# Causal depthwise convolution, argmax-routed expert matmuls and residual add

A Trainium2 kernel in raw Bass, and a series of changes to it. Each change is traced through the code, then its result is given.

The kernel convolves four groups of two sequences, chunk by chunk of 128 channels. The tensor engine handles some taps through diagonal matrices, ACT seeds `y_t` with the bias (and with tap 7 in the chunks without tensor-engine taps), and the vector engine adds the remaining taps in an interleaved order counted by `taps_done`. Each finished chunk is transposed into `turn_ps`, copied by ACT into `stage` and stored to `y_dram`, while router logits build up in PSUM bank 4. Routing then places the tokens in slots of 128 per expert, and GpSimd gathers the rows, which are turned, split into high and low halves, multiplied by the expert weights, added to `x` and scattered to `out`. Hand-placed semaphores order all engines and DMAs.

## The reference

~~~python
import numpy as np
import jax
import jax.numpy as jnp
def _softmax(x, axis=-1):
    return jax.nn.softmax(x, axis=axis)
def _gelu(x):
    return jax.nn.gelu(x, approximate=True)
def _silu(x):
    return jax.nn.silu(x)
def _sigmoid(x):
    return jax.nn.sigmoid(x)
def _layernorm(x, axis=-1, eps=1e-05):
    m = jnp.mean(x, axis=axis, keepdims=True)
    v = jnp.var(x, axis=axis, keepdims=True)
    return (x - m) / jnp.sqrt(v + eps)
def _scatter_add(tgt, idx, src, axis=0):
    return tgt.at[idx].add(src)
def _segment_sum(src, seg, n):
    return jax.ops.segment_sum(src, seg, n)
kernel_name = 'mk_adaln_ffn_d1_seqx_r2_c54201'
def setup_inputs(seed: int=0):
    np.random.seed(seed)
    _w = jnp.asarray
    def _rec_inputs():
        import jax
        import jax.numpy as jnp
        _rk = jax.random.key(seed)
        x = -0.000125 + 0.9999 * jax.random.normal(jax.random.fold_in(_rk, 1), (8, 512, 1024), jnp.float32)
        _lenS = 512 - jax.random.randint(jax.random.fold_in(_rk, 7), (8,), 0, max(1, 512 // 4) + 1, jnp.int32)
        _lenS2 = 512 - jax.random.randint(jax.random.fold_in(_rk, 8), (8,), 0, max(1, 512 // 4) + 1, jnp.int32)
        cond_2048 = 0.000782532 + 0.100527 * jax.random.normal(jax.random.fold_in(_rk, 11), (8, 1024), jnp.float32)
        return (x, cond_2048)
    x, cond_2048 = _rec_inputs()
    def _L0_cond_setup():
        import jax, jax.numpy as jnp
        import numpy as np
        key = jax.random.key(seed)
        k1, k2, k3 = jax.random.split(key, 3)
        B, L, D, K = (4, 2048, 1024, 4)
        x = jax.random.normal(k1, (B, L, D), dtype=jnp.float32)
        w = jax.random.normal(k2, (K, 1, D), dtype=jnp.float32) * 0.1
        b = jax.random.normal(k3, (D,), dtype=jnp.float32) * 0.1
        return {'x': x, 'w': w, 'b': b}
    _L0_cond_all = _L0_cond_setup()
    _L0_cond_in = {k: v for k, v in _L0_cond_all.items() if k in ('b',)}
    del _L0_cond_all
    def _L0_ffn_setup():
        import jax, jax.numpy as jnp
        import numpy as np
        B, S, H, E = (2, 2048, 1024, 8)
        key = jax.random.key(seed)
        k1, k2, k3 = jax.random.split(key, 3)
        x = jax.random.normal(k1, (B, S, H), dtype=jnp.float32)
        w_router = jax.random.normal(k2, (E, H), dtype=jnp.float32) * (1.0 / np.sqrt(H))
        w_experts = jax.random.normal(k3, (E, H, H), dtype=jnp.float32) * (1.0 / np.sqrt(H))
        return {'x': x, 'w_router': w_router, 'w_experts': w_experts}
    _L0_ffn_all = _L0_ffn_setup()
    _L0_ffn_in = {k: v for k, v in _L0_ffn_all.items() if k in ('w_router', 'w_experts')}
    del _L0_ffn_all
    return {'x': x, 'cond_2048': cond_2048, 'L0_cond_b': _L0_cond_in['b'], 'L0_ffn_w_router': _L0_ffn_in['w_router'], 'L0_ffn_w_experts': _L0_ffn_in['w_experts']}
def reference(x, cond_2048, L0_cond_b, L0_ffn_w_router, L0_ffn_w_experts):
    import jax
    import jax.numpy as jnp
    def _L0_cond_ref(x, w, b):
        import jax, jax.numpy as jnp
        import numpy as np
        K = w.shape[0]
        D = x.shape[-1]
        y = jax.lax.conv_general_dilated(x, w, window_strides=(1,), padding=[(K - 1, 0)], feature_group_count=D, dimension_numbers=('NWC', 'WIO', 'NWC'))
        return y + b
    def _L0_ffn_ref(x, w_router, w_experts):
        import jax, jax.numpy as jnp
        import numpy as np
        B, S, H, E = (2, 2048, 1024, 8)
        logits = jnp.einsum('bsh,eh->bse', x, w_router)
        idx = jnp.argmax(logits, axis=-1)
        all_out = jnp.einsum('bsh,efh->bsef', x, w_experts)
        out = jnp.take_along_axis(all_out, idx[:, :, None, None], axis=2)[:, :, 0, :]
        return out
    x = x + _L0_ffn_ref(_L0_cond_ref(x, cond_2048[:, None, :], L0_cond_b), L0_ffn_w_router, L0_ffn_w_experts)
    return x
_drawn_inputs = setup_inputs
def setup_inputs(seed=0):
    import zlib
    import numpy as np
    out = dict(_drawn_inputs(seed))
    spreads = {}
    factors = {}
    for name, (base, spread) in spreads.items():
        noise = np.random.default_rng([zlib.crc32(name.encode()), seed]).standard_normal(out[name].shape)
        drawn = base * np.exp(spread * noise) if base else spread * noise
        out[name] = jnp.asarray(drawn.astype(out[name].dtype))
    for name, factor in factors.items():
        out[name] = (out[name] * factor).astype(out[name].dtype)
    return out
~~~

## The kernel

This version passes the check below.

~~~python
from contextlib import ExitStack
import numpy as np
import concourse.bass as bass
from concourse import mybir
ALU = mybir.AluOpType
ACT = mybir.ActivationFunctionType
AX = mybir.AxisListType
F32 = mybir.dt.float32
F32R = mybir.dt.float32r
BF16 = mybir.dt.bfloat16
I32 = mybir.dt.int32
U32 = mybir.dt.uint32
P = 128
BATCH, SEQ, H, TAPS, EXPERTS = 8, 512, 1024, 8, 8
TOKENS = BATCH * SEQ
HC = H // P
TILES = TOKENS // P
PAD = TAPS - 1
HALF = 512
GROUP = 2
GROUPS = BATCH // GROUP
TPG = GROUP * SEQ // P
MOST_SLOTS = (TOKENS + EXPERTS * (P - 1)) // P
RING = 2
ROUNDS = -(-MOST_SLOTS // RING)
SLOTS = ROUNDS * RING + 1
HI, LO = 0, 1
WBUFS = 2
RAW = HC
W_SIZE = 2 * HC * H
PE_COUNT = [0, 0, 4, 5, 0, 0, 4, 5]
PE_TAPS = [list(range(n)) for n in PE_COUNT]
ACT_TAP = TAPS - 1
DVE_TAPS = [[k for k in range(TAPS) if k >= n and (n or k != ACT_TAP)] for n in PE_COUNT]
PE_CHUNKS = [c for c in range(HC) if PE_COUNT[c]]
N_PE = len(PE_CHUNKS)
assert N_PE % 2 == 0
DIAG = {ck: n for n, ck in enumerate((c, k) for c in range(HC) for k in PE_TAPS[c])}
LAG = 4
C_IDENT, C_BEFORE, C_ONES, C_IOTA = 0, P, 2 * P, 3 * P
C_FIRST = 4 * P
C_SLOT = C_FIRST + EXPERTS
C_TILE = C_SLOT + SLOTS
C_ROW = C_TILE + TILES
C_SPLIT = C_ROW + 1
C_CARRY = C_SPLIT + TILES
N_CONST = C_CARRY + EXPERTS * TILES
def shape_constants():
    c = np.zeros((P, N_CONST), np.float32)
    c[:, C_IDENT:C_IDENT + P] = np.eye(P)
    c[:, C_BEFORE:C_BEFORE + P] = np.triu(np.ones((P, P)), 1)
    c[:, C_ONES:C_ONES + P] = 1.0
    c[:, C_IOTA:C_IOTA + P] = np.arange(P)
    c[:, C_FIRST:C_FIRST + EXPERTS] = EXPERTS - np.arange(EXPERTS)
    c[:, C_SLOT:C_SLOT + SLOTS] = np.arange(SLOTS)
    c[:, C_TILE:C_TILE + TILES] = np.arange(TILES) + 1
    c[:, C_ROW] = np.arange(P)
    c[:, C_SPLIT:C_SPLIT + TILES] = P * np.arange(TILES)
    c[:, C_CARRY:C_CARRY + EXPERTS * TILES] = (np.arange(EXPERTS * TILES) % TILES > 0)
    return c
def dve_schedule():
    lanes = [[(c, k) for c in range(n, HC, 2) for k in DVE_TAPS[c]] for n in range(2)]
    order, last, done = [], {}, {}
    for n in range(max(map(len, lanes))):
        for lane in lanes:
            if n < len(lane):
                c, k = lane[n]
                order.append((c, k, last.get(c)))
                last[c] = len(order) - 1
                done[c] = len(order)
    return order, done
DVE_ORDER, DVE_DONE = dve_schedule()
DVE_PER_GROUP = len(DVE_ORDER)
def build(nc, x_t, x_rows, conv_w, conv_b, router, experts, consts, out):
    ctx = ExitStack()
    with ctx:
        def sb(name, shape, dt=F32):
            return ctx.enter_context(nc.sbuf_tensor(name, shape, dt))
        def sem(name):
            return ctx.enter_context(nc.semaphore(name))
        y_dram = nc.dram_tensor("y_dram", [TOKENS, H], F32, kind="Internal").ap()
        x_size, y_size = HC * GROUP * (PAD + SEQ), HC * GROUP * SEQ
        w_at = -(-nc.sbuf_base // 32) * 32
        w_all = sb("w_all", [P, max(WBUFS * W_SIZE, (WBUFS - 1) * W_SIZE + x_size + y_size)], F32R)
        assert nc.sbuf_base >= w_at + 4 * WBUFS * W_SIZE
        conv_at = w_at + 4 * (WBUFS - 1) * W_SIZE
        x_sb = nc.alloc_sbuf_tensor_at("x_sb", [P, HC, GROUP, PAD + SEQ], F32, offset=conv_at)
        y_t = nc.alloc_sbuf_tensor_at("y_t", [P, HC, GROUP, SEQ], F32, offset=conv_at + 4 * x_size)
        w_raw = sb("w_raw", [P, RAW, H])
        rows = sb("rows", [P, 2 * RING, H])
        y_row, x_row = rows[:, 0:RING, :], rows[:, RING:2 * RING, :]
        stage = [rows[:, 2 * n:2 * n + 2, :].rearrange("p a n -> p (a n)").rearrange("p (j n) -> p j n", j=TPG)
                 for n in range(2)]
        ys_at = -(-nc.sbuf_base // 32) * 32
        ys = sb("ys", [P, 2, RING, HC, P], F32R)
        assert len(DIAG) * P <= 2 * RING * HC * P and nc.sbuf_base >= ys_at + 4 * 2 * RING * HC * P
        diag = nc.alloc_sbuf_tensor_at("diag", [P, len(DIAG), P], F32, offset=ys_at)
        cst = sb("cst", [P, N_CONST])
        taps = sb("taps", [P, HC, TAPS])
        bias = sb("bias", [P, HC])
        wr = sb("wr", [P, HC, EXPERTS])
        logits = sb("logits", [P, TILES, EXPERTS])
        top = sb("top", [P, TILES])
        pick = sb("pick", [P, TILES, EXPERTS])
        place = sb("place", [P, EXPERTS, TILES])
        chosen = sb("chosen", [P, TILES, EXPERTS], BF16)
        before = sb("before", [P, 2 * P], BF16)
        scan = sb("scan", [P, EXPERTS, TILES])
        small = sb("small", [P, 6, EXPERTS])
        many = sb("many", [P, EXPERTS, TILES])
        pos = sb("pos", [P, TILES])
        pos_i = sb("pos_i", [P, 3, TILES], I32)
        slot_cmp = sb("slot_cmp", [P, SLOTS, EXPERTS])
        slot_f = sb("slot_f", [P, SLOTS])
        slot_expert = sb("slot_expert", [P, SLOTS], I32)
        slot_first = sb("slot_first", [P, SLOTS], I32)
        ids = sb("ids", [P, 4, SLOTS])
        ids_i = sb("ids_i", [P, SLOTS], I32)
        idx = sb("idx", [P, 2, RING], I32)
        last_round = sb("last_round", [P, 3], I32)
        full_rounds = sb("full_rounds", [P, 1], I32)
        w_sb = w_all[:, 0:WBUFS * W_SIZE]
        ident = cst[:, C_IDENT:C_IDENT + P]
        x_flat = x_sb[:, :, :, :].rearrange("p c b s -> p (c b s)")
        nA, nB = TILES * P // 2, TILES * SLOTS
        row_hot = x_flat[:, 0:nA].bitcast(BF16).rearrange("p (t r) -> p t r", t=TILES)
        slot_hot = x_flat[:, nA:nA + nB].bitcast(BF16).rearrange("p (t s) -> p t s", t=TILES)
        slot_eq = x_flat[:, nA + nB:nA + 2 * nB].rearrange("p (t s) -> p t s", t=TILES)
        ps = ctx.enter_context(nc.psum_tensor("ps", [P, 8, HALF], F32))
        conv_ps = [ps[:, 2 * n:2 * n + 2, :] for n in range(2)]
        logit_ps = ps[:, 4, 0:TILES * EXPERTS].rearrange("p (t e) -> p t e", t=TILES)
        rank_ps = ps[:, 0, 0:EXPERTS * TILES]
        total_ps = ps[:, 1, 0:EXPERTS * TILES]
        ids_ps = ps[:, 2, 0:2 * SLOTS]
        turn_ps = [ps[:, 6 + h, :] for h in range(2)]
        turn_both = ps[:, 6:8, :].rearrange("p a n -> p (a n)")
        out_ps = [ps[:, 2 * k:2 * k + 2, :].rearrange("p a n -> p (a n)") for k in range(RING)]
        taps_in = sem("taps_in")
        bias_in = sem("bias_in")
        ident_in = sem("ident_in")
        const_in = sem("const_in")
        router_in = sem("router_in")
        before_ready = sem("before_ready")
        diag_ready = sem("diag_ready")
        pads_zero = sem("pads_zero")
        x_in = [sem(f"x_in{c}") for c in range(HC)]
        conv_mm = sem("conv_mm")
        conv_seed = sem("conv_seed")
        taps_done = sem("taps_done")
        turned = sem("turned")
        turn_copied = sem("turn_copied")
        logit_done = sem("logit_done")
        y_out = [sem(f"y_out{n}") for n in range(2)]
        route_step = sem("route_step")
        chosen_ready = sem("chosen_ready")
        ranked = sem("ranked")
        slot_known = sem("slot_known")
        hot_ready = sem("hot_ready")
        row_hot_ready = sem("row_hot_ready")
        ids_done = sem("ids_done")
        slots_ready = sem("slots_ready")
        ids_ready = sem("ids_ready")
        raw_in = [sem(f"raw_in{n}") for n in range(RAW)]
        w_hi = sem("w_hi")
        w_split = sem("w_split")
        idx_ready = sem("idx_ready")
        dma_allowed = sem("dma_allowed")
        y_got = [sem(f"y_got{n}") for n in range(RING)]
        x_got = [sem(f"x_got{n}") for n in range(RING)]
        ys_turned = sem("ys_turned")
        ys_hi = sem("ys_hi")
        ys_lo = sem("ys_lo")
        gemm_done = sem("gemm_done")
        res_done = sem("res_done")
        row_out = [sem(f"row_out{n}") for n in range(RING)]
        block = ctx.enter_context(nc.Block())
        TURN_LATE = 2
        HOT = 8
        LOW_FIRST = 4
        HIGH_SECOND = 4
        def pe_units(g, c):
            return g * N_PE + sum(m <= c for m in PE_CHUNKS)
        @block.sync
        def _(sp):
            def load_x(g, c):
                src = x_t[g, c] if isinstance(g, int) else x_t[bass.ds(g, 1), c].rearrange("g p b s -> (g p) b s")
                sp.dma_start(x_sb[:, c, :, PAD:], src).then_inc(x_in[c], 16)
            def load_raw(e, c, first):
                if not first:
                    sp.wait_ge(w_split, e * HC + (c + 1 - RAW))
                src = (experts[e, :, c, :] if isinstance(e, int)
                       else experts[bass.ds(e, 1), :, c, :].rearrange("e p f -> (e p) f"))
                sp.dma_start(w_raw[:, c % RAW, :], src).then_inc(raw_in[c % RAW], 16)
            def store_y(g, m):
                sp.wait_ge(turn_copied, (g * HC + 2 * m + 2) * 2)
                sp.dma_start(y_dram[bass.ds(g * (TPG * P), TPG * P), 2 * m * P:(2 * m + 2) * P]
                             .rearrange("(j p) n -> p j n", p=P), stage[m % 2]).then_inc(y_out[m % 2], 16)
            sp.dma_start(taps[:, :, :], conv_w).then_inc(taps_in, 16)
            load_x(0, 0)
            sp.dma_start(bias[:, :], conv_b).then_inc(bias_in, 16)
            load_x(0, 1)
            sp.dma_start(ident, consts[:, C_IDENT:C_IDENT + P]).then_inc(ident_in, 16)
            load_x(0, PE_CHUNKS[0])
            sp.dma_start(wr[:, :, :], router).then_inc(router_in, 16)
            for c in range(2, HC):
                if c != PE_CHUNKS[0]:
                    load_x(0, c)
            sp.dma_start(cst[:, P:], consts[:, P:]).then_inc(const_in, 16)
            for c in range(HC):
                load_raw(0, c, True)
            with sp.Fori(0, GROUPS - 1) as g:
                for c in range(HC):
                    sp.wait_ge(taps_done, g * DVE_PER_GROUP + DVE_DONE[c])
                    load_x(g + 1, c)
                    if c % 2 == 1 and c > 2:
                        store_y(g, (c - 3) // 2)
                store_y(g, HC // 2 - 1)
            for m in range(HC // 2):
                store_y(GROUPS - 1, m)
            with sp.Fori(1, EXPERTS) as e:
                for c in range(HC):
                    load_raw(e, c, False)
        @block.scalar
        def _(act):
            act.wait_ge(pads_zero, 1)
            nc.scalar.activation(top[:, 0:PAD], x_sb[:, 0, 0, 0:PAD], ACT.Identity)
            act.wait_ge(taps_in, 16)
            act.wait_ge(bias_in, 16)
            def seed(g, c, first):
                if not first:
                    act.wait_ge(turned, ((g - 1) * HC + c + 1) * 2)
                if PE_COUNT[c]:
                    act.wait_ge(conv_mm, pe_units(g, c))
                    nc.scalar.activation(y_t[:, c, :, :], conv_ps[PE_CHUNKS.index(c) % 2], ACT.Identity,
                                         bias=bias[:, c:c + 1]).then_inc(conv_seed, 1)
                else:
                    act.wait_ge(x_in[c], (g + 1) * 16)
                    nc.scalar.activation(y_t[:, c, :, :], x_sb[:, c, :, ACT_TAP:ACT_TAP + SEQ], ACT.Identity,
                                         bias=bias[:, c:c + 1], scale=taps[:, c, ACT_TAP:ACT_TAP + 1]).then_inc(conv_seed, 1)
            def copy_out(g, c, first):
                for h in range(2):
                    act.wait_ge(turned, (g * HC + c) * 2 + h + 1)
                    if c % 2 == 0 and h == 0 and not (first and c < 4):
                        act.wait_ge(y_out[c // 2 % 2], g * 32 + c // 4 * 16)
                    nc.scalar.copy(stage[c // 2 % 2][:, 4 * h:4 * h + 4, c % 2 * P:(c % 2 + 1) * P],
                                   turn_ps[h].rearrange("p (j n) -> p j n", j=TPG // 2)).then_inc(turn_copied, 1)
            def high(e, buf, c):
                act.wait_ge(raw_in[c % RAW], (e * (HC // RAW) + (c // RAW + 1)) * 16)
                nc.scalar.copy(w_sb[:, bass.ds(buf * W_SIZE + c * H, H)], w_raw[:, c % RAW, :]).then_inc(w_hi, 1)
            for c in range(HC):
                seed(0, c, True)
                if c >= LAG:
                    copy_out(0, c - LAG, True)
            with act.Fori(1, GROUPS) as g:
                for c in range(HC):
                    seed(g, c, False)
                    copy_out(g - (c < LAG), (c - LAG) % HC, False)
            for c in range(HC):
                high(0, 0, c)
            for c in range(LAG, HC):
                copy_out(GROUPS - 1, c, False)
            act.wait_ge(ids_ready, 1)
            for c in range(HIGH_SECOND):
                high(1, 1, c)
            act.wait_ge(slots_ready, 1)
            def slot(i, k, first):
                t = i * RING + k
                act.wait_ge(ys_turned, t + 1)
                if not first:
                    act.wait_ge(gemm_done, i * RING + (k + 1 - RING))
                nc.scalar.copy(ys[:, HI, k, :, :].rearrange("p c s -> p (c s)"), turn_both).then_inc(ys_hi, 1)
                if first and k == 0:
                    for c in range(HIGH_SECOND, HC):
                        high(1, 1, c)
                if first:
                    return
                new = act.value_load(slot_first[0:1, bass.ds(t - 1, 1)], min_val=0, max_val=1)
                with act.If(new == 1):
                    e = act.value_load(slot_expert[0:1, bass.ds(t - 1, 1)], min_val=1, max_val=EXPERTS - 2)
                    act.wait_ge(gemm_done, t - 1)
                    for c in range(HC):
                        high(e + 1, (e + 1) % WBUFS, c)
            for k in range(RING):
                slot(0, k, True)
            last = act.value_load(last_round[0:1, 2:3], min_val=0, max_val=ROUNDS - 1)
            with act.Fori(1, ROUNDS) as i:
                with act.If(i < last + 1):
                    for k in range(RING):
                        slot(i, k, False)
        @block.vector
        def _(dve):
            nc.vector.memset(x_sb[:, :, :, 0:PAD], 0.0).then_inc(pads_zero, 1)
            dve.wait_ge(taps_in, 16)
            dve.wait_ge(pads_zero, 1)
            with dve.Fori(0, GROUPS) as g:
                for c, k, before in DVE_ORDER:
                    if before is None:
                        dve.wait_ge(x_in[c], (g + 1) * 16)
                        dve.wait_ge(conv_seed, g * HC + c + 1)
                    else:
                        dve.wait_ge(taps_done, g * DVE_PER_GROUP + before + 1)
                    y = y_t[:, c, :, :]
                    nc.vector.scalar_tensor_tensor(out=y, in0=x_sb[:, c, :, k:k + SEQ], scalar=taps[:, c, k:k + 1],
                                                   in1=y, op0=ALU.mult, op1=ALU.add).then_inc(taps_done, 1)
            def low(e, buf, c):
                dve.wait_ge(w_hi, e * HC + c + 1)
                nc.vector.tensor_tensor(w_sb[:, bass.ds(buf * W_SIZE + (HC + c) * H, H)], w_raw[:, c % RAW, :],
                                        w_sb[:, bass.ds(buf * W_SIZE + c * H, H)].bitcast(F32), ALU.subtract
                                        ).then_inc(w_split, 1)
            for c in range(LOW_FIRST):
                low(0, 0, c)
            steps = [0]
            def step(ins):
                steps[0] += 1
                ins.then_inc(route_step, 1)
                dve.wait_ge(route_step, steps[0])
            def per_token(a):
                return a.unsqueeze(2).to_broadcast([P, TILES, EXPERTS])
            def per_tile(a):
                return a.unsqueeze(1).to_broadcast([P, TILES, EXPERTS])
            dve.wait_ge(logit_done, GROUPS * HC)
            dve.wait_ge(const_in, 16)
            step(nc.vector.tensor_copy(logits[:, :, :], logit_ps))
            step(nc.vector.tensor_reduce(top[:, :], logits[:, :, :], AX.X, ALU.max))
            step(nc.vector.tensor_tensor(pick[:, :, :], logits[:, :, :], per_token(top[:, :]), ALU.is_equal))
            step(nc.vector.tensor_tensor(pick[:, :, :], pick[:, :, :], per_tile(cst[:, C_FIRST:C_FIRST + EXPERTS]), ALU.mult))
            step(nc.vector.tensor_reduce(top[:, :], pick[:, :, :], AX.X, ALU.max))
            step(nc.vector.tensor_scalar(top[:, :], top[:, :], 1.0, None, ALU.max))
            nc.vector.tensor_tensor(chosen[:, :, :], per_token(top[:, :]), per_tile(cst[:, C_FIRST:C_FIRST + EXPERTS]),
                                    ALU.is_equal).then_inc(chosen_ready, 1)
            dve.wait_ge(ranked, 1)
            flat = scan[:, :, :].rearrange("p e t -> p (e t)")
            step(nc.vector.tensor_tensor_scan(flat, cst[:, C_CARRY:C_CARRY + EXPERTS * TILES], total_ps, 0.0, ALU.mult, ALU.add))
            step(nc.vector.tensor_tensor(many[:, :, :], scan[:, :, TILES - 1].unsqueeze(2).to_broadcast([P, EXPERTS, TILES]),
                                         cst[:, C_SPLIT:C_SPLIT + TILES].unsqueeze(1).to_broadcast([P, EXPERTS, TILES]),
                                         ALU.is_gt))
            step(nc.vector.tensor_reduce(small[:, 2, :], many[:, :, :], AX.X, ALU.add))
            step(nc.vector.tensor_scalar(small[:, 2, :], small[:, 2, :], 1.0, None, ALU.max))
            end, start = small[:, 0, :], small[:, 3, :]
            step(nc.vector.tensor_tensor_scan(end, cst[:, C_ONES:C_ONES + EXPERTS], small[:, 2, :], 0.0, ALU.mult, ALU.add))
            step(nc.vector.tensor_tensor(start, end, small[:, 2, :], ALU.subtract))
            step(nc.vector.scalar_tensor_tensor(out=place[:, :, :], in0=start.unsqueeze(2).to_broadcast([P, EXPERTS, TILES]),
                                                scalar=float(P), in1=scan[:, :, :], op0=ALU.mult, op1=ALU.add))
            step(nc.vector.tensor_tensor(place[:, :, :].rearrange("p e t -> p (e t)"), rank_ps,
                                         place[:, :, :].rearrange("p e t -> p (e t)"), ALU.add))
            step(nc.vector.tensor_tensor(pick[:, :, :], place[:, :, :].rearrange("p e t -> p t e"), chosen[:, :, :], ALU.mult))
            step(nc.vector.tensor_reduce(pos[:, :], pick[:, :, :], AX.X, ALU.add))
            step(nc.vector.tensor_copy(pos_i[:, 0, :], pos[:, :]))
            step(nc.vector.tensor_scalar(pos_i[:, 1, :], pos_i[:, 0, :], P - 1, None, ALU.bitwise_and))
            step(nc.vector.tensor_scalar(pos_i[:, 2, :], pos_i[:, 0, :], 7, None, ALU.logical_shift_right))
            nc.vector.tensor_tensor(slot_eq, pos_i[:, 2, :].unsqueeze(2).to_broadcast([P, TILES, SLOTS]),
                                    cst[:, C_SLOT:C_SLOT + SLOTS].unsqueeze(1).to_broadcast([P, TILES, SLOTS]),
                                    ALU.is_equal).then_inc(slot_known, 1)
            dve.wait_ge(slot_known, 1)
            nc.vector.tensor_scalar(slot_hot[:, :, 0:SLOTS], slot_eq, cst[:, C_ROW:C_ROW + 1], None, ALU.mult
                                    ).then_inc(hot_ready, 1)
            for t in range(0, TILES, HOT):
                nc.vector.tensor_tensor(row_hot[:, t:t + HOT, :], pos_i[:, 1, t:t + HOT].unsqueeze(2).to_broadcast([P, HOT, P]),
                                        cst[:, C_IOTA:C_IOTA + P].unsqueeze(1).to_broadcast([P, HOT, P]), ALU.is_equal
                                        ).then_inc(row_hot_ready, 1)
            low(0, 0, LOW_FIRST)
            dve.wait_ge(ids_done, 1)
            step(nc.vector.tensor_copy(ids[:, 0:2, :].rearrange("p a s -> p (a s)"), ids_ps))
            step(nc.vector.tensor_scalar(ids[:, 2, :], ids[:, 1, :], 0.5, float(2 * TOKENS), ALU.is_lt, ALU.mult))
            step(nc.vector.scalar_tensor_tensor(out=ids[:, 3, :], in0=ids[:, 1, :], scalar=float(P), in1=ids[:, 0, :],
                                                op0=ALU.mult, op1=ALU.add))
            nc.vector.scalar_tensor_tensor(out=ids_i[:, :], in0=ids[:, 3, :], scalar=float(-P), in1=ids[:, 2, :],
                                           op0=ALU.add, op1=ALU.add).then_inc(ids_ready, 1)
            def per_slot(a, n):
                return a.unsqueeze(1).to_broadcast([P, SLOTS, n])
            def slots(n):
                return cst[:, C_SLOT:C_SLOT + SLOTS].unsqueeze(2).to_broadcast([P, SLOTS, n])
            step(nc.vector.tensor_tensor(slot_cmp[:, :, :], slots(EXPERTS), per_slot(end, EXPERTS), ALU.is_ge))
            step(nc.vector.tensor_reduce(slot_f[:, :], slot_cmp[:, :, :], AX.X, ALU.add))
            step(nc.vector.tensor_scalar(slot_expert[:, :], slot_f[:, :], float(EXPERTS - 1), None, ALU.min))
            step(nc.vector.tensor_tensor(slot_cmp[:, :, 0:EXPERTS - 2], slots(EXPERTS - 2),
                                         per_slot(start[:, 1:EXPERTS - 1], EXPERTS - 2), ALU.is_equal))
            step(nc.vector.tensor_reduce(slot_f[:, :], slot_cmp[:, :, 0:EXPERTS - 2], AX.X, ALU.add))
            step(nc.vector.tensor_copy(slot_first[:, :], slot_f[:, :]))
            step(nc.vector.tensor_copy(last_round[:, 0:1], end[:, EXPERTS - 1:EXPERTS]))
            step(nc.vector.tensor_scalar(last_round[:, 1:2], last_round[:, 0:1], -1.0, None, ALU.add))
            step(nc.vector.tensor_scalar(full_rounds[:, :], last_round[:, 0:1], RING.bit_length() - 1, None,
                                         ALU.logical_shift_right))
            nc.vector.tensor_scalar(last_round[:, 2:3], last_round[:, 1:2], RING.bit_length() - 1, None, ALU.logical_shift_right
                                    ).then_inc(slots_ready, 1)
            low(0, 0, LOW_FIRST + 1)
            dve.wait_ge(slots_ready, 1)
            def residual(i, k):
                dve.wait_ge(gemm_done, i * RING + k + 1)
                dve.wait_ge(x_got[k], (i + 1) * 16)
                nc.vector.tensor_tensor(x_row[:, k, :], out_ps[k], x_row[:, k, :], ALU.add).then_inc(res_done, 1)
            def slot(i, k, first):
                t = i * RING + k
                dve.wait_ge(ys_hi, t + 1)
                nc.vector.tensor_tensor(ys[:, LO, k, :, :].rearrange("p c s -> p (c s)"), turn_both,
                                        ys[:, HI, k, :, :].rearrange("p c s -> p (c s)").bitcast(F32), ALU.subtract
                                        ).then_inc(ys_lo, 1)
                if first and k == 0:
                    for c in range(LOW_FIRST + 2, HC):
                        low(0, 0, c)
                    for c in range(HC):
                        low(1, 1, c)
                if first:
                    return
                residual(i - 1, k)
                new = dve.value_load(slot_first[0:1, bass.ds(t - 1, 1)], min_val=0, max_val=1)
                with dve.If(new == 1):
                    e = dve.value_load(slot_expert[0:1, bass.ds(t - 1, 1)], min_val=1, max_val=EXPERTS - 2)
                    for c in range(HC):
                        low(e + 1, (e + 1) % WBUFS, c)
            for k in range(RING):
                slot(0, k, True)
            last = dve.value_load(last_round[0:1, 2:3], min_val=0, max_val=ROUNDS - 1)
            full = dve.value_load(full_rounds[0:1, 0:1], min_val=0, max_val=ROUNDS)
            with dve.Fori(1, ROUNDS) as i:
                with dve.If(i < last + 1):
                    for k in range(RING):
                        slot(i, k, False)
            residual(last, 0)
            with dve.If(last < full):
                residual(last, 1)
        @block.tensor
        def _(pe):
            pe.wait_ge(ident_in, 16)
            pe.wait_ge(router_in, 16)
            pe.wait_ge(pads_zero, 1)
            def conv(g, c, first):
                n = PE_CHUNKS.index(c)
                if first:
                    pe.wait_ge(diag_ready, 1 + DIAG[c, PE_TAPS[c][-1]])
                pe.wait_ge(x_in[c], (g + 1) * 16)
                if not (first and n < 2):
                    back = PE_CHUNKS[n - 2 if n >= 2 else N_PE - 1 - (N_PE - 1 - n) % 2]
                    pe.wait_ge(conv_seed, (g if n >= 2 else g - 1) * HC + back + 1)
                for b in range(GROUP):
                    for k in PE_TAPS[c]:
                        mm = nc.tensor.matmul(conv_ps[n % 2][:, b, :], diag[:, DIAG[c, k], :], x_sb[:, c, b, k:k + SEQ],
                                              start=(k == PE_TAPS[c][0]), stop=(k == PE_TAPS[c][-1]))
                mm.then_inc(conv_mm, 1)
            def logits_of(g, c, j):
                return nc.tensor.matmul(ps[:, 4, bass.ds((g * TPG + j) * EXPERTS, EXPERTS)],
                                        y_t[:, c, :, :].rearrange("p b s -> p (b s)")[:, j * P:(j + 1) * P], wr[:, c, :],
                                        start=(c == 0 and j == 0), stop=(c == HC - 1 and j == TPG - 1), skip_group_check=True)
            def wait_taps(g, c):
                pe.wait_ge(taps_done, g * DVE_PER_GROUP + DVE_DONE[c])
            def turn_y(g, c, first, with_logits):
                for h in range(2):
                    if not (first and c == 0):
                        pe.wait_ge(turn_copied, (g * HC + c) * 2 + h - 1)
                    for q in range(TPG // 2):
                        j = h * (TPG // 2) + q
                        tr = nc.tensor.transpose(turn_ps[h][:, q * P:(q + 1) * P],
                                                 y_t[:, c, :, :].rearrange("p b s -> p (b s)")[:, j * P:(j + 1) * P], ident)
                        if q == TPG // 2 - 1:
                            tr.then_inc(turned, 1)
                        if with_logits:
                            mm = logits_of(g, c, j)
                if with_logits:
                    mm.then_inc(logit_done, 1)
            for c in range(HC):
                if PE_COUNT[c]:
                    conv(0, c, True)
                if c >= LAG:
                    wait_taps(0, c - LAG)
                    turn_y(0, c - LAG, True, True)
            with pe.Fori(1, GROUPS) as g:
                for c in range(HC):
                    if PE_COUNT[c]:
                        conv(g, c, False)
                    wait_taps(g - (c < LAG), (c - LAG) % HC)
                    turn_y(g - (c < LAG), (c - LAG) % HC, False, True)
            for c in range(LAG, HC):
                wait_taps(GROUPS - 1, c)
                for j in range(TPG):
                    mm = logits_of(GROUPS - 1, c, j)
                mm.then_inc(logit_done, 1)
            for c in range(LAG, HC - TURN_LATE):
                turn_y(GROUPS - 1, c, False, False)
            pe.wait_ge(chosen_ready, 1)
            hot = chosen[:, :, :].rearrange("p t e -> p e t")
            pe.wait_ge(before_ready, 2)
            nc.tensor.matmul(total_ps, before[:, P:], hot, start=True, stop=True)
            nc.tensor.matmul(rank_ps, before[:, 0:P], hot, start=True, stop=True).then_inc(ranked, 1)
            for c in range(HC - TURN_LATE, HC):
                turn_y(GROUPS - 1, c, False, False)
            pe.wait_ge(hot_ready, 2)
            for t in range(TILES):
                if t % HOT == 0:
                    pe.wait_ge(row_hot_ready, t // HOT + 1)
                mm = nc.tensor.matmul(ids_ps, row_hot[:, t, :], slot_hot[:, t, :], start=(t == 0), stop=(t == TILES - 1))
            mm.then_inc(ids_done, 1)
            def turn(i, k, first):
                pe.wait_ge(y_got[k], (i + 1) * 16)
                if not first:
                    pe.wait_ge(ys_lo, i * RING + k)
                for c in range(HC):
                    tr = nc.tensor.transpose(turn_ps[c // 4][:, c % 4 * P:(c % 4 + 1) * P],
                                             y_row[:, k, c * P:(c + 1) * P], ident)
                tr.then_inc(ys_turned, 1)
            def gemm(i, k, first):
                e = pe.value_load(slot_expert[0:1, bass.ds(i * RING + k, 1)], min_val=0, max_val=EXPERTS - 1)
                pe.wait_ge(ys_lo, i * RING + k + 1)
                if not (first and k == 0):
                    pe.wait_ge(w_split, (e + 1) * HC)
                if not first:
                    pe.wait_ge(res_done, i * RING + (k + 1 - RING))
                at = (e % WBUFS) * W_SIZE
                for c in range(HC):
                    if first and k == 0:
                        pe.wait_ge(w_split, c + 1)
                    for a, b in ((HI, HI), (HI, LO), (LO, HI)):
                        for f in range(2):
                            mm = nc.tensor.matmul(out_ps[k][:, f * HALF:(f + 1) * HALF], ys[:, a, k, c, :],
                                                  w_sb[:, bass.ds(at + ((b * HC + c) * H + f * HALF), HALF)],
                                                  start=(c == 0 and (a, b) == (HI, HI)),
                                                  stop=(c == HC - 1 and (a, b) == (LO, HI)))
                mm.then_inc(gemm_done, 1)
            pe.wait_ge(slots_ready, 1)
            turn(0, 0, True)
            for k in range(RING):
                turn((k + 1) // RING, (k + 1) % RING, False)
                gemm(0, k, True)
            last = pe.value_load(last_round[0:1, 2:3], min_val=0, max_val=ROUNDS - 1)
            full = pe.value_load(full_rounds[0:1, 0:1], min_val=0, max_val=ROUNDS)
            with pe.Fori(1, ROUNDS) as i:
                with pe.If(i < last + 1):
                    turn(i, 1, False)
                    gemm(i, 0, False)
                    with pe.If(i < full):
                        turn(i + 1, 0, False)
                        gemm(i, 1, False)
        @block.gpsimd
        def _(pool):
            last_token = pool.alloc_register("last_token")
            pool.wait_ge(ident_in, 16)
            pool.wait_ge(taps_in, 16)
            for (c, k), n in DIAG.items():
                nc.gpsimd.tensor_scalar(diag[:, n, :], ident, taps[:, c, k:k + 1], None, ALU.mult).then_inc(diag_ready, 1)
            pool.wait_ge(const_in, 16)
            nc.gpsimd.tensor_tensor(before[:, 0:P], cst[:, C_BEFORE:C_BEFORE + P], cst[:, C_ONES:C_ONES + P], ALU.subtract
                                    ).then_inc(before_ready, 1)
            nc.gpsimd.tensor_copy(before[:, P:], cst[:, C_ONES:C_ONES + P]).then_inc(before_ready, 1)
            pool.wait_ge(slot_known, 1)
            nc.gpsimd.tensor_tensor(slot_hot[:, :, SLOTS:], slot_eq,
                                    cst[:, C_TILE:C_TILE + TILES].unsqueeze(2).to_broadcast([P, TILES, SLOTS]),
                                    ALU.mult).then_inc(hot_ready, 1)
            def look_up(n, t, k, nth):
                nc.gpsimd.tensor_copy(idx[:, n, k:k + 1], ids_i[:, bass.ds(t, 1)]).then_inc(idx_ready, 1)
                pool.wait_ge(idx_ready, nth)
                pool.sem_inc(dma_allowed, 1)
                return bass.IndirectOffsetOnAxis(ap=idx[:, n, k:k + 1].bitcast(U32), axis=0)
            def gather_y(i, k, first):
                t = i * RING + k
                if not first:
                    pool.wait_ge(ys_turned, t + (1 - RING))
                    pool.sem_inc(dma_allowed, 1)
                nth = t + 1 + (t - 1) if not (first and k == 0) else 1
                at = look_up(0, t, k, nth)
                nc.gpsimd.indirect_dma_start(y_row[:, k, :], None, y_dram, at, bounds_check=last_token,
                                             oob_is_err=False).then_inc(y_got[k], 16)
            def gather_x(i, k, first):
                t = i * RING + k
                if not first:
                    pool.wait_ge(row_out[k], i * 16)
                    pool.sem_inc(dma_allowed, 1)
                at = look_up(1, t, k, (t + 2) + (t + 1))
                nc.gpsimd.indirect_dma_start(x_row[:, k, :], None, x_rows, at, bounds_check=last_token,
                                             oob_is_err=False).then_inc(x_got[k], 16)
            def scatter(i, k):
                pool.wait_ge(res_done, i * RING + k + 1)
                pool.sem_inc(dma_allowed, 1)
                at = bass.IndirectOffsetOnAxis(ap=idx[:, 1, k:k + 1].bitcast(U32), axis=0)
                nc.gpsimd.indirect_dma_start(out, at, x_row[:, k, :], None, bounds_check=last_token,
                                             oob_is_err=False).then_inc(row_out[k], 16)
            pool.reg_mov(last_token, TOKENS - 1)
            for n in range(2):
                pool.wait_ge(y_out[n], 16 * GROUPS * HC // 4)
            pool.wait_ge(ids_ready, 1)
            gather_y(0, 0, True)
            gather_y(0, 1, True)
            gather_x(0, 0, True)
            gather_y(1, 0, False)
            gather_x(0, 1, True)
            pool.wait_ge(slots_ready, 1)
            last = pool.value_load(last_round[0:1, 2:3], min_val=0, max_val=ROUNDS - 1)
            full = pool.value_load(full_rounds[0:1, 0:1], min_val=0, max_val=ROUNDS)
            with pool.Fori(1, ROUNDS) as i:
                with pool.If(i < last + 1):
                    for k in range(RING):
                        gather_y(i + (k + 1) // RING, (k + 1) % RING, False)
                        scatter(i - 1, k)
                        gather_x(i, k, False)
            scatter(last, 0)
            with pool.If(last < full):
                scatter(last, 1)
            pool.wait_ge(row_out[0], (last + 1) * 16)
            pool.wait_ge(row_out[1], full * 16)
def kernel(x, cond_2048, L0_cond_b, L0_ffn_w_router, L0_ffn_w_experts):
    import numpy as _np
    import concourse.bacc as _bacc
    from concourse import mybir as _mybir
    from concourse.bass_utils import run_bass_kernel_spmd as _run
    x = _np.asarray(x)
    arrays = {
        "x_t": x.reshape(GROUPS, GROUP, SEQ, HC, P).transpose(0, 3, 4, 1, 2),
        "x_rows": x.reshape(TOKENS, H),
        "conv_w": _np.asarray(cond_2048).reshape(TAPS, HC, P).transpose(2, 1, 0),
        "conv_b": _np.asarray(L0_cond_b).reshape(HC, P).transpose(1, 0),
        "router": _np.asarray(L0_ffn_w_router).reshape(EXPERTS, HC, P).transpose(2, 1, 0),
        "experts": _np.asarray(L0_ffn_w_experts).reshape(EXPERTS, H, HC, P).transpose(0, 3, 2, 1),
        "consts": shape_constants(),
    }
    arrays = {k: _np.ascontiguousarray(v) for k, v in arrays.items()}
    nc = _bacc.Bacc("TRN2", target_bir_lowering=False, num_devices=1)
    args = [nc.dram_tensor(k, v.shape, _mybir.dt.from_np(v.dtype), kind="ExternalInput").ap() for k, v in arrays.items()]
    out = nc.dram_tensor("out", (TOKENS, H), _mybir.dt.float32, kind="ExternalOutput").ap()
    build(nc, *args, out)
    r = _run(nc, [arrays], core_ids=[0])
    return r.results[0]["out"].reshape(BATCH, SEQ, H)
~~~

## The check

Each version is built for the chip and then run in the instruction-level simulator with its race detector on. The run must end, and the outputs must be finite and agree with the reference within bounds. A version can fail by a data race (a PSUM bank conflict among them), a semaphore race, a deadlock, NaN or inf, wrong values, a read of memory that it has not written, or a refusal by the build. The simulator fills memory that was never written with NaN and refuses most reads of bytes that still belong to an earlier tile.

## Change 1, to the kernel above

~~~diff
--- before.py
+++ after.py
@@ -28,7 +28,7 @@
 WBUFS = 2
 RAW = HC
 W_SIZE = 2 * HC * H
-PE_COUNT = [0, 0, 4, 5, 0, 0, 4, 5]
+PE_COUNT = [0, 0, 5, 5, 0, 0, 5, 4]
 PE_TAPS = [list(range(n)) for n in PE_COUNT]
 ACT_TAP = TAPS - 1
 DVE_TAPS = [[k for k in range(TAPS) if k >= n and (n or k != ACT_TAP)] for n in PE_COUNT]
~~~

The change gives chunk 2 and chunk 6 five convolution taps on the tensor engine and chunk 7 four, so `DIAG`, `DVE_TAPS` and `DVE_ORDER` are derived anew. Two things are to be checked: whether every wait on `taps_done` still names the count at which the chunk's last vector tap is done, and whether `diag` with its new number of blocks fits under `ys` and is covered by `diag_ready`.

`DVE_TAPS` now holds 7, 7, 3, 3, 7, 7, 3 and 4 taps, so the even lane of `dve_schedule` has 20 entries and the odd lane 21. Interleaved, they give `DVE_PER_GROUP` 41 and `DVE_DONE` 13, 14, 19, 20, 33, 34, 39, 41. The wait before `load_x(g + 1, c)` and the one in `wait_taps` both use `g * DVE_PER_GROUP + DVE_DONE[c]`. Every tap adds one to `taps_done` and the vector queue is strict FIFO, so that count means the chunk's last tap has completed. Chunk 7's last tap is the 41st and itself waits for 40 through `before + 1`.

`DIAG` has 5 + 5 + 5 + 4 = 19 blocks of 128 floats, 2432 per partition, against 2 * 2 * 8 * 128 = 4096 in `ys`. GpSimd fills them in `DIAG` order, one `diag_ready` each, and `conv` waits for 5, 10, 15 and 19, each the chunk's last block. `ys` is first written behind `ys_turned`, raised by a transpose issued after every convolution. Matmuls complete in program order, so `diag` is no longer read by then.

Verdict: it passes the check.

Result: the version passed the check.

## Change 2, to the kernel above

~~~diff
--- before.py
+++ after.py
@@ -28,7 +28,7 @@
 WBUFS = 2
 RAW = HC
 W_SIZE = 2 * HC * H
-PE_COUNT = [0, 0, 4, 5, 0, 0, 4, 5]
+PE_COUNT = [0, 0, 5, 5, 0, 0, 5, 5]
 PE_TAPS = [list(range(n)) for n in PE_COUNT]
 ACT_TAP = TAPS - 1
 DVE_TAPS = [[k for k in range(TAPS) if k >= n and (n or k != ACT_TAP)] for n in PE_COUNT]
@@ -424,7 +424,7 @@
             pe.wait_ge(ident_in, 16)
             pe.wait_ge(router_in, 16)
             pe.wait_ge(pads_zero, 1)
-            def conv(g, c, first):
+            def conv_wait(g, c, first):
                 n = PE_CHUNKS.index(c)
                 if first:
                     pe.wait_ge(diag_ready, 1 + DIAG[c, PE_TAPS[c][-1]])
@@ -432,57 +432,62 @@
                 if not (first and n < 2):
                     back = PE_CHUNKS[n - 2 if n >= 2 else N_PE - 1 - (N_PE - 1 - n) % 2]
                     pe.wait_ge(conv_seed, (g if n >= 2 else g - 1) * HC + back + 1)
-                for b in range(GROUP):
-                    for k in PE_TAPS[c]:
-                        mm = nc.tensor.matmul(conv_ps[n % 2][:, b, :], diag[:, DIAG[c, k], :], x_sb[:, c, b, k:k + SEQ],
-                                              start=(k == PE_TAPS[c][0]), stop=(k == PE_TAPS[c][-1]))
-                mm.then_inc(conv_mm, 1)
-            def logits_of(g, c, j):
-                return nc.tensor.matmul(ps[:, 4, bass.ds((g * TPG + j) * EXPERTS, EXPERTS)],
-                                        y_t[:, c, :, :].rearrange("p b s -> p (b s)")[:, j * P:(j + 1) * P], wr[:, c, :],
-                                        start=(c == 0 and j == 0), stop=(c == HC - 1 and j == TPG - 1), skip_group_check=True)
+            def conv_tap(c, n):
+                b, k = divmod(n, PE_COUNT[c])
+                mm = nc.tensor.matmul(conv_ps[PE_CHUNKS.index(c) % 2][:, b, :], diag[:, DIAG[c, PE_TAPS[c][k]], :],
+                                      x_sb[:, c, b, PE_TAPS[c][k]:PE_TAPS[c][k] + SEQ],
+                                      start=(k == 0), stop=(k == PE_COUNT[c] - 1))
+                if n == GROUP * PE_COUNT[c] - 1:
+                    mm.then_inc(conv_mm, 1)
+            def y_tile(c, j):
+                return y_t[:, c, :, :].rearrange("p b s -> p (b s)")[:, j * P:(j + 1) * P]
+            def turn_y(g, c, first, j):
+                if j % (TPG // 2) == 0 and not (first and c == 0):
+                    pe.wait_ge(turn_copied, (g * HC + c) * 2 + j // (TPG // 2) - 1)
+                at = j % (TPG // 2) * P
+                tr = nc.tensor.transpose(turn_ps[j // (TPG // 2)][:, at:at + P], y_tile(c, j), ident)
+                if j % (TPG // 2) == TPG // 2 - 1:
+                    tr.then_inc(turned, 1)
+            def add_logits(g, c, j):
+                mm = nc.tensor.matmul(ps[:, 4, bass.ds((g * TPG + j) * EXPERTS, EXPERTS)], y_tile(c, j), wr[:, c, :],
+                                      start=(c == 0 and j == 0), stop=(c == HC - 1 and j == TPG - 1), skip_group_check=True)
+                if j == TPG - 1:
+                    mm.then_inc(logit_done, 1)
             def wait_taps(g, c):
                 pe.wait_ge(taps_done, g * DVE_PER_GROUP + DVE_DONE[c])
-            def turn_y(g, c, first, with_logits):
-                for h in range(2):
-                    if not (first and c == 0):
-                        pe.wait_ge(turn_copied, (g * HC + c) * 2 + h - 1)
-                    for q in range(TPG // 2):
-                        j = h * (TPG // 2) + q
-                        tr = nc.tensor.transpose(turn_ps[h][:, q * P:(q + 1) * P],
-                                                 y_t[:, c, :, :].rearrange("p b s -> p (b s)")[:, j * P:(j + 1) * P], ident)
-                        if q == TPG // 2 - 1:
-                            tr.then_inc(turned, 1)
-                        if with_logits:
-                            mm = logits_of(g, c, j)
-                if with_logits:
-                    mm.then_inc(logit_done, 1)
+            def conv_and_turn(g, c, first, back_g):
+                back = (c - LAG) % HC
+                taps_mm = GROUP * PE_COUNT[c]
+                if taps_mm:
+                    conv_wait(g, c, first)
+                for n in range(max(taps_mm, TPG)):
+                    if n < taps_mm:
+                        conv_tap(c, n)
+                    if n < TPG and back_g is not None:
+                        if n == 0:
+                            wait_taps(back_g, back)
+                        turn_y(back_g, back, first, n)
+                        add_logits(back_g, back, n)
             for c in range(HC):
-                if PE_COUNT[c]:
-                    conv(0, c, True)
-                if c >= LAG:
-                    wait_taps(0, c - LAG)
-                    turn_y(0, c - LAG, True, True)
+                conv_and_turn(0, c, True, 0 if c >= LAG else None)
             with pe.Fori(1, GROUPS) as g:
                 for c in range(HC):
-                    if PE_COUNT[c]:
-                        conv(g, c, False)
-                    wait_taps(g - (c < LAG), (c - LAG) % HC)
-                    turn_y(g - (c < LAG), (c - LAG) % HC, False, True)
+                    conv_and_turn(g, c, False, g - (c < LAG))
             for c in range(LAG, HC):
                 wait_taps(GROUPS - 1, c)
                 for j in range(TPG):
-                    mm = logits_of(GROUPS - 1, c, j)
-                mm.then_inc(logit_done, 1)
+                    add_logits(GROUPS - 1, c, j)
             for c in range(LAG, HC - TURN_LATE):
-                turn_y(GROUPS - 1, c, False, False)
+                for j in range(TPG):
+                    turn_y(GROUPS - 1, c, False, j)
             pe.wait_ge(chosen_ready, 1)
             hot = chosen[:, :, :].rearrange("p t e -> p e t")
             pe.wait_ge(before_ready, 2)
             nc.tensor.matmul(total_ps, before[:, P:], hot, start=True, stop=True)
             nc.tensor.matmul(rank_ps, before[:, 0:P], hot, start=True, stop=True).then_inc(ranked, 1)
             for c in range(HC - TURN_LATE, HC):
-                turn_y(GROUPS - 1, c, False, False)
+                for j in range(TPG):
+                    turn_y(GROUPS - 1, c, False, j)
             pe.wait_ge(hot_ready, 2)
             for t in range(TILES):
                 if t % HOT == 0:
~~~

The change gives four chunks five tensor-engine taps each and interleaves a chunk's convolution matmuls with the transposes and logits of an earlier chunk. Two things are to be checked: whether the `wait_taps` and `turn_copied` waits now inside a convolution can be met before its `conv_mm` increment, and whether the interleaved matmuls keep each accumulation in `conv_ps` and logits bank 4 intact.

For chunks 2, 3, 6 and 7, tap 9 increments `conv_mm`, behind `wait_taps` and two `turn_copied` waits for chunk `back` (in group 0 only at chunks 6 and 7). A group has 40 vector taps. At chunks 6 and 7 the wait is for counts 19 and 20, which take seeds 0 to 3 of that group; at chunks 2 and 3 it is for 39 and 40 of the group before. All those convolutions stand earlier on the tensor engine. `turn_y` asks only for copies through chunk `back - 1`, which ACT issues between `seed(g, c - 1)` and `seed(g, c)`. None of them waits for this `conv_mm`.

`conv_ps` lies in banks 0 to 3, one bank per `b`, and `divmod(n, PE_COUNT[c])` finishes five taps of one `b` before the other, with `start` at `k == 0`. Transposes write banks 6 and 7, logits bank 4. The Trainium skill's PSUM page states that a first matmul clears bits of its own bank only, so no convolution sum is disturbed. In bank 4 `start` comes only at chunk 0, `j` 0, after chunk 7 of the group before; finished columns keep their data.

Verdict: it passes the check.

Result: the version passed the check.

## Change 3, on top of change 1

~~~diff
--- before.py
+++ after.py
@@ -532,14 +532,17 @@
         @block.gpsimd
         def _(pool):
             last_token = pool.alloc_register("last_token")
-            pool.wait_ge(ident_in, 16)
+            pool.wait_ge(const_in, 16)
             pool.wait_ge(taps_in, 16)
             for (c, k), n in DIAG.items():
                 nc.gpsimd.tensor_scalar(diag[:, n, :], ident, taps[:, c, k:k + 1], None, ALU.mult).then_inc(diag_ready, 1)
-            pool.wait_ge(const_in, 16)
             nc.gpsimd.tensor_tensor(before[:, 0:P], cst[:, C_BEFORE:C_BEFORE + P], cst[:, C_ONES:C_ONES + P], ALU.subtract
                                     ).then_inc(before_ready, 1)
             nc.gpsimd.tensor_copy(before[:, P:], cst[:, C_ONES:C_ONES + P]).then_inc(before_ready, 1)
+            for c in range(HC):
+                pool.wait_ge(w_hi, c + 1)
+                nc.gpsimd.tensor_tensor(w_sb[:, (HC + c) * H:(HC + c + 1) * H], w_raw[:, c, :],
+                                        w_sb[:, c * H:(c + 1) * H].bitcast(F32), ALU.subtract).then_inc(w_split, 1)
             pool.wait_ge(slot_known, 1)
             nc.gpsimd.tensor_tensor(slot_hot[:, :, SLOTS:], slot_eq,
                                     cst[:, C_TILE:C_TILE + TILES].unsqueeze(2).to_broadcast([P, TILES, SLOTS]),
~~~

The change makes GpSimd wait on `const_in` instead of `ident_in` before building `diag`, and adds a GpSimd loop that writes the low halves of the first expert's weights. Two things are to be checked: whether the waits ahead of `diag` guarantee that `ident` has landed, and whether each low half in `w_sb` has one writer and one `w_split` increment, as the waits on that semaphore assume.

SP loads `ident` over 128 partitions and later `cst[:, P:]`, also over 128 partitions. By the Trainium skill's DMA page such copies use all 16 engines, and each engine's semaphore increment lands only after that engine's earlier writes. `const_in` at 16 therefore covers `ident`, and `taps_in` covers `taps`, so `diag` is built from landed data.

The new loop writes `w_sb[:, (HC + c) * H:(HC + c + 1) * H]` for `c` 0 to 7. On the vector engine `low(0, 0, c)` starts at `buf * W_SIZE + (HC + c) * H` with `buf` 0: the same 1024 columns for the same eight chunks. Both wait for `w_hi` at `c + 1`, which ACT raises, and for chunks 0 to 4 neither waits for the other. At chunk 0 two engines write one piece of `w_all` unordered.

`w_split` also receives 16 increments for expert 0, so `(e + 1) * HC` = 16 passes without expert 1's low halves. That fault acts later: SP reaches `load_raw(1, 0, False)` behind the last `store_y`, which needs turns issued after `chosen_ready`, and the vector engine raises that after `low(0, 0, 0)`.

Verdict: it fails with a data race.

Result: the version failed with a data race.

~~~text
RaceCondition: Single-core race (core 0)
WRITE(w_all) without proper synchronization with prior op WRITE(w_all) which is Pool instruction #27, but this WRITE is only synchronized with Pool instructions through #24.
Prior Instruction I-3323 :  PL TensorTensor wait:S[w_hi]>=1 out=[dt.float32r@w_all_set+8192:[[32880, 128], [1, 1024]]] in=[dt.float32@w_raw_set:[[8192, 128], [1, 1024]], dt.float32@w_all_set:[[32880, 128], [1, 1024]]] op=AluOpType.subtract  update:S[w_split]++1
Current Instruction I-970 : DVE TensorTensor wait:S[w_hi]>=1 out=[dt.float32r@w_all_set+8192:[[32880, 128], [1, 1024]]] in=[dt.float32@w_raw_set:[[8192, 128], [1, 1024]], dt.float32@w_all_set:[[32880, 128], [1, 1024]]] op=AluOpType.subtract  update:S[w_split]++1
~~~
